# A change to a kernel

A Trainium2 kernel in raw Bass for eight cores. Each change is traced through the code before it is run; then its result is given, and at the end why.

## The inputs

From the reference program:

~~~python
kernel_name = 'mk_sandwich_d1_jaxref_1024_84814b'
def setup_inputs(seed: int = 0):
    np.random.seed(seed)
    _w = jnp.asarray
    def _L0_attn_setup():
        import jax, jax.numpy as jnp
        import numpy as np
        HIDDEN = 1024
        HEADS = 16
        HEAD_DIM = HIDDEN // HEADS
        SCALE = HEAD_DIM ** (-0.5)
        EPS = 1e-06
        key = jax.random.key(seed)
        k1, k2, k3, k4, k5 = jax.random.split(key, 5)
        B, S = (2, 2048)
        std = HIDDEN ** (-0.5)
        return {'x': jax.random.normal(k1, (B, S, HIDDEN), dtype=jnp.float32), 'Wq': jax.random.normal(k2, (HIDDEN, HIDDEN), dtype=jnp.float32) * std, 'Wk': jax.random.normal(k3, (HIDDEN, HIDDEN), dtype=jnp.float32) * std, 'Wv': jax.random.normal(k4, (HIDDEN, HIDDEN), dtype=jnp.float32) * std, 'Wo': jax.random.normal(k5, (HIDDEN, HIDDEN), dtype=jnp.float32) * std}
    _L0_attn_in = _L0_attn_setup()
    def _L0_ffn_setup():
        import jax, jax.numpy as jnp
        import numpy as np
        D_IN, D_HID = (1024, 4096)
        def _ternary(key, shape):
            return jax.random.randint(key, shape, -1, 2).astype(jnp.float32)
        def _tlin(x, w, s):
            return jnp.einsum('bsi,oi->bso', x, w) * s
        key = jax.random.key(seed)
        ks = jax.random.split(key, 12)
        inv = lambda fan: 1.0 / np.sqrt(fan).astype(np.float32)
        return {'x': jax.random.normal(ks[0], (4, 2048, D_IN), dtype=jnp.float32), 'w1_w': _ternary(ks[1], (D_HID, D_IN)), 'w1_s': jax.random.uniform(ks[2], (D_HID,), dtype=jnp.float32) * inv(D_IN), 'w2_w': _ternary(ks[3], (D_HID, D_IN)), 'w2_s': jax.random.uniform(ks[4], (D_HID,), dtype=jnp.float32) * inv(D_IN), 'h1_w': _ternary(ks[5], (D_HID, D_HID)), 'h1_s': jax.random.uniform(ks[6], (D_HID,), dtype=jnp.float32) * inv(D_HID), 'h2_w': _ternary(ks[7], (D_HID, D_HID)), 'h2_s': jax.random.uniform(ks[8], (D_HID,), dtype=jnp.float32) * inv(D_HID), 'w3_w': _ternary(ks[9], (D_IN, D_HID)), 'w3_s': jax.random.uniform(ks[10], (D_IN,), dtype=jnp.float32) * inv(D_HID)}
    _L0_ffn_in = _L0_ffn_setup()
    _d = {
        "L0_attn_x": _L0_attn_in["x"],
        "L0_attn_Wq": _L0_attn_in["Wq"],
        "L0_attn_Wk": _L0_attn_in["Wk"],
        "L0_attn_Wv": _L0_attn_in["Wv"],
        "L0_attn_Wo": _L0_attn_in["Wo"],
        "L0_ffn_w1_w": _L0_ffn_in["w1_w"],
        "L0_ffn_w1_s": _L0_ffn_in["w1_s"],
        "L0_ffn_w2_w": _L0_ffn_in["w2_w"],
        "L0_ffn_w2_s": _L0_ffn_in["w2_s"],
        "L0_ffn_h1_w": _L0_ffn_in["h1_w"],
        "L0_ffn_h1_s": _L0_ffn_in["h1_s"],
        "L0_ffn_h2_w": _L0_ffn_in["h2_w"],
        "L0_ffn_h2_s": _L0_ffn_in["h2_s"],
        "L0_ffn_w3_w": _L0_ffn_in["w3_w"],
        "L0_ffn_w3_s": _L0_ffn_in["w3_s"],
    }
    _x0 = _d["L0_attn_x"]
    _d["L0_attn_x"] = jax.random.normal(jax.random.fold_in(jax.random.key(seed), 1), (2, 8192, 1024), dtype=_x0.dtype)
    del _x0
    return _d
~~~

## The kernel

This version passes the check below. Parts that the changes do not touch are left out, as marked.

~~~python
import numpy as np
from contextlib import ExitStack
import concourse.bass as bass
import concourse.mybir as mybir
from concourse.bass_utils import run_bass_kernel_spmd
F32 = mybir.dt.float32
BF16 = mybir.dt.bfloat16
AF = mybir.ActivationFunctionType
ALU = mybir.AluOpType
D, NH, DH, NCD, DHID, NCH = 1024, 16, 64, 8, 4096, 32
S_ALL, T_OWN = 8192, 2048
QT = 512
NQT = T_OWN // QT
BLK = 512
NBLK = S_ALL // BLK
NKC = S_ALL // 128
CK = 1024
NCK = S_ALL // CK
EPS_LN = 1e-5
EPS_ATT = 1e-6
ATT_SCALE = DH ** -0.5
INV_SQRT2 = 0.7071067811865476
WO0, W12_0, H1_0, H2_0, W3_0, NWB = 0, 2, 18, 50, 82, 90
ENGS = ("pe", "act", "dve", "sy", "gp")
class Item:
    def __init__(self, cost, fn, blk=None, last=False):
        self.w, self.fn, self.blk, self.last = cost, fn, blk, last
class Builder:
    def __init__(self):
        self.nc = bass.Bass("TRN2", target_bir_lowering=False)
        self.ctx = ExitStack()
        self.streams = {e: [] for e in ENGS}
        self.sems, self.cnt = {}, {}
        self.waited = {e: {} for e in ENGS}
    def sem(self, name):
        self.sems[name] = self.ctx.enter_context(self.nc.semaphore(name))
        self.cnt[name] = 0
        return name
    def emit(self, eng, fn, waits=(), inc=None, n=1):
        need = {}
        for s, v in waits:
            if v > self.waited[eng].get(s, 0):
                need[s] = max(v, need.get(s, 0))
        self.waited[eng].update(need)
        wl = [(self.sems[s], v) for s, v in need.items()]
        if inc is None:
            inc = eng
        self.cnt[inc] += n
        h = self.sems[inc]
        def closure(e, fn=fn, wl=wl, h=h, n=n):
            for hw, v in wl:
                e.wait_ge(hw, v)
            fn(e).then_inc(h, n)
        self.streams[eng].append(closure)
        return (inc, self.cnt[inc])
    def dma(self, eng, dst, src, sem, waits=()):
        return self.emit(eng, lambda e: e.dma_start(dst, src), waits, inc=sem, n=16)
    def act(self, out, in_, func, waits, **more):
        return self.emit("act", lambda e: e.activation(out, in_, func, **more), waits)
    def now(self, *engs):
        return [(s, self.cnt[s]) for s in engs if self.cnt[s] > 0]
    def put_off(self, ticks, fn):
        if ticks:
            self.steps.append((self.ticks + ticks, fn))
        else:
            fn()
    def tick(self):
        self.ticks += 1
        due = [fn for t, fn in self.steps if t <= self.ticks]
        self.steps = [(t, fn) for t, fn in self.steps if t > self.ticks]
        for fn in due:
            fn()
    def place(self, name, cols, dtype, off_kb, parts=128):
        off = int(off_kb * 1024)
        t = self.nc.alloc_sbuf_tensor_at(name, [parts, cols], dtype, offset=self.base + off)
        return t
    def tensors(self):
        nc = self.nc
        def din(n, s):
            return nc.dram_tensor(n, s, F32, kind="ExternalInput").ap()
# ... lines 81 to 88 left out
        self.out = nc.dram_tensor("out", [NQT, NCD, 128, QT], F32, kind="ExternalOutput").ap()
        self.K_sc = nc.dram_tensor("K_sc", [NCD, 128, S_ALL], BF16).ap()
        self.V_sc = nc.dram_tensor("V_sc", [NCD, 128, S_ALL], BF16).ap()
        self.Q_sc = nc.dram_tensor("Q_sc", [NQT, NCD, 128, QT], BF16).ap()
        self.y1_sc = nc.dram_tensor("y1_sc", [NQT, NCD, 128, QT], F32).ap()
        self.slab = self.ctx.enter_context(nc.sbuf_tensor("slab", [128, 207 * 1024], mybir.dt.uint8))
        self.base = nc.sbuf_base - 207 * 1024
        P = self.place
# ... lines 97 to 109 left out
        small = o
        def sm(name, cols, dtype=F32):
            nonlocal small
            t = P(name, cols, dtype, small)
            small += -(-cols * (4 if dtype == F32 else 2) // 32) * 32 / 1024
            return t
        self.onesb = sm("onesb", 128, BF16)
        self.onesf = sm("onesf", 128)
        self.idt = sm("idt", 128)
        self.rk, self.rv = sm("rk", NKC), sm("rv", NKC)
        self.s1b, self.s2b = sm("s1b", NCH), sm("s2b", NCH)
        self.hs1b, self.hs2b = sm("hs1b", NCH), sm("hs2b", NCH)
        self.he1, self.he2 = sm("he1", NCH), sm("he2", NCH)
        self.hh1, self.hh2 = sm("hh1", NCH), sm("hh2", NCH)
        self.s3b = sm("s3b", 8)
        self.epsl = sm("epsl", 8)
        self.mva = sm("mva", 2 * NKC)
        self.bns = [sm(f"bns{i}", 12) for i in range(2)]
        self.dg = [sm(f"dg{i}", 128) for i in range(2)]
        o = 43.0
        assert small <= o, small
        b = o
        self.wf = {}
        self.wbf = {n: P(n + "b", NCD * D, BF16, b + 16 * i) for i, n in enumerate(("wq", "wk", "wv"))}
        self.xTb = [P(f"xTb{i}", NCD * BLK, BF16, b + 48 + 8 * i) for i in range(2)]
        self.xrb = [P(f"xrb{i}", D, F32, b + 64 + 4 * i) for i in range(2)]
        self.kblk = [P(f"kblk{i}", NCD * BLK, BF16, b + 72 + 8 * i) for i in range(2)]
        self.vblk = [P(f"vblk{i}", NCD * BLK, BF16, b + 88 + 8 * i) for i in range(2)]
        self.oacc = P("oacc", NCD * QT, F32, b + 104)
        self.rsacc = P("rsacc", NCD // 2 * 1024, F32, b + 120)
        self.rs64 = P("rs64", NCD // 2 * QT, F32, b + 136)
        self.q0 = P("q0", NCD * QT, BF16, b + 152)
        self.qst = [P("qst0", QT, BF16, b + 160), P("qst1", QT, BF16, b + 163)]
        self.Rb = [P("Rb0", QT, F32, b + 161), P("Rb1", QT, F32, 24)]
        self.stgB = P("stgB", NCD * D, F32, b + 88)
        self.stgA = P("stgA", NCD * D, F32, b + 120)
        self.io = [P(f"io{i}", QT, F32, b + 2 * i) for i in range(4)]
        self.y1b = P("y1b", NCD * QT, BF16, b + 8)
        self.ln2 = P("ln2", NCD * QT, BF16, b + 8)
        self.wring = [P(f"wring{i}", 4096, BF16, b + 16 + 8 * i) for i in range(3)]
        self.tmp = [P(f"tmp{i}", QT, F32, b + 40 + 2 * i) for i in range(4)]
        self.asq = P("asq", NCD * 2 * QT, BF16, b + 48)
        self.y1 = P("y1", NCD * QT, F32, b + 48)
        self.kring = [P(f"kring{i}", CK, BF16, b + 64 + 2 * i) for i in range(4)]
        self.fb1 = P("fb1", NCH * QT, BF16, b + 72)
        self.fb2 = P("fb2", NCH * QT, BF16, b + 104)
        self.f = P("f", NCD * QT, BF16, b + 104)
        self.fsq = P("fsq", NCD * QT, BF16, b + 112)
        self.tmp += [P(f"tmp{i}", QT, F32, b + 136 + 2 * (i - 4)) for i in (4, 5)]
        self.y1sq = [P(f"y1sq{i}", QT, BF16, b + (140 + i if i < 4 else 156 + i)) for i in range(NCD)]
        self.vring = [P(f"vring{i}", CK, BF16, b + 144 + 2 * i) for i in range(4)]
        self.lnm = [P(f"lnm{i}", QT, F32, b + 152 + 2 * i) for i in range(2)]
        self.lnr = [P(f"lnr{i}", QT, F32, b + 156 + 2 * i) for i in range(2)]
        self.rsx = P("rsx", QT, F32, b + 154)
        self.xs = [P(f"xs{i}", QT, F32, b + (64 if i < 4 else 136) + 2 * i) for i in range(NCD)]
        self.qst8 = [P(f"qst8_{i}", QT, BF16, 12 + i) for i in range(8)]
        ps = lambda n, c: self.ctx.enter_context(nc.psum_tensor(n, [128, c], F32))
        self.psS = ps("psS", 2048)
        self.psO = ps("psO", 512)
        self.psF = [ps(f"psF{i}", 512) for i in range(3)]
    def semaphores(self):
        names = ["pe", "act", "dve", "gp", "ld_c", "ld_wf0", "ld_wf1", "ld_wf2", "ld_wf3", "ld_wv0", "ld_wv1", "ld_wv2",
                 "ld_wv3", "ld_wq0", "ld_wq1", "ld_wq2", "ld_wq3",
                 "ld_x0", "ld_x1", "ld_r0", "ld_r1", "ld_w0", "ld_w1", "ld_w2",
                 "ld_k0", "ld_k1", "ld_k2", "ld_k3", "ld_v0", "ld_v1", "ld_v2", "ld_v3", "ld_q0", "ld_q1",
                 "ld_i0", "ld_i1", "ld_i2", "ld_i3", "st_k0", "st_k1", "st_v0", "st_v1", "st_q0", "st_q1", "st_q2", "st_q3", "st_q4", "st_q5", "st_q6", "st_q7", "st_y",
                 "st_o0", "st_o1", "st_o2", "st_o3", "st_e0", "st_e1", "st_e2", "st_e3", "st_e4", "st_e5"]
        for s in names:
            self.sem(s)
    def bank(self):
        i = self.fq.pop(0)
        return i, self.f_free[i]
    def give(self, i, waits):
        self.f_free[i] = list(waits)
        self.fq.append(i)
    def tslot(self):
        i = self.tn % 6
        self.tn += 1
        return i, self.t_free[i]
    def start(self):
        E = self.emit
        self.fq, self.f_free = [0, 1, 2], [[], [], []]
        E("gp", lambda e: e.memset(self.onesb[:], 1.0))
        E("gp", lambda e: e.memset(self.onesf[:], 1.0))
        self.ones_ok = [E("gp", lambda e: e.memset(self.epsl[:], EPS_LN))]
        self.xfree = [[], []]
        self.load_x(0)
        toks = {}
        quarter = [slice(i * 2 * D, (i + 1) * 2 * D) for i in range(4)]
        toks["wk"] = [self.dma("sy", self.stgA[:, sl], self.wqkv["wk"][:, sl], f"ld_wf{i}")
                      for i, sl in enumerate(quarter)]
        self.rfree = [[], []]
        self.xr_tok = {}
        for t in range(2):
            self.load_r(t)
        toks["wv"] = [self.dma("sy", self.stgB[:, sl], self.wqkv["wv"][:, sl], f"ld_wv{i}")
                      for i, sl in enumerate(quarter)]
        for src, dst in ((self.s1, self.s1b), (self.s2, self.s2b), (self.hs1, self.hs1b),
                         (self.hs2, self.hs2b), (self.ident, self.idt)):
            self.dma("sy", dst[:], src, "ld_c")
        self.c_ok = [self.dma("sy", self.s3b[:], self.s3, "ld_c")]
        self.w_ok["wk"] = self.fold(self.stgA, self.wbf["wk"], toks["wk"], 0)
        for t in range(2):
            self.stats_tile(t)
        toks["wq"] = [self.dma("sy", self.stgA[:, sl], self.wqkv["wq"][:, sl], f"ld_wq{i}", self.w_ok["wk"])
                      for i, sl in enumerate(quarter)]
        self.load_x(1, toks["wv"][-1:])
        items = self.proj_items(0)
# ... lines 218 to 259 left out
    def load_x(self, b, waits=()):
        p = b % 2
        src = self.xT[b if b < NBLK else b - NBLK + 2]
        self.xtok[b] = self.dma("gp", self.xTb[p][:], src, f"ld_x{p}", self.xfree[p] + list(waits))
    def load_r(self, t):
        p = t % 2
        self.xr_tok[t] = self.dma("sy", self.xrb[p][:], self.xr[t], f"ld_r{p}", self.rfree[p])
    def stats_tile(self, t):
        p = t % 2
        E = self.emit
        for h in range(2):
            E("dve", lambda e, h=h: e.bn_stats(self.bns[p][:, h * 6:h * 6 + 6],
                                               self.xrb[p][:, h * 512:h * 512 + 512]), [self.xr_tok[t]])
        self.rfree[p] = self.now("dve")
        if t + 2 < NKC:
            self.load_r(t + 2)
        self.var_ok = E("dve", lambda e: e.bn_aggr(self.mva[:, 2 * t:2 * t + 2], self.bns[p][:, 0:12]),
                        self.now("dve"))
    def stats_rows(self, t0, t1):
        var = bass.AP(self.mva, 2 * t0 + 1, [[2 * NKC, 128], [2, t1 - t0]])
        a = self.act(self.rv[:, t0:t1], var, AF.Ln, [self.var_ok] + self.ones_ok, bias=self.epsl[:, 0:1])
        a = self.act(self.rv[:, t0:t1], self.rv[:, t0:t1], AF.Exp, [a], scale=-0.5)
        d = self.emit("dve", lambda e: e.tensor_scalar_mul(self.rk[:, t0:t1], self.rv[:, t0:t1], ATT_SCALE), [a])
        for t in range(t0, t1):
            self.r_ok[t] = [a, d]
    def proj_items(self, pos):
        E = self.emit
        p = pos % 2
        b = pos if pos < NBLK else pos - NBLK + 2
        items = []
        x = self.xTb[p]
        def k_item(oc):
            bk, fw = self.bank()
            def mm(e):
                for ic in range(NCD):
                    i = e.matmul(self.psF[bk][:], self.wbf["wk"][:, ic * D + oc * 128: ic * D + oc * 128 + 128],
                                 x[:, ic * BLK:(ic + 1) * BLK], start=(ic == 0), stop=(ic == NCD - 1))
                return i
            t = E("pe", mm, [self.xtok[pos], self.w_ok["wk"][oc // 2]] + fw)
            kb = self.kblk[p][:, oc * BLK:(oc + 1) * BLK]
            if pos == 0:
                d = self.act(kb, self.psF[bk][:], AF.Copy, [t])
            else:
                d = E("dve", lambda e: e.tensor_copy(kb, self.psF[bk][:]), [t] + self.kfree[p])
# ... lines 304 to 312 left out
            def mm(e):
                for ic in range(NCD):
                    i = e.matmul(self.psF[bk][:], x[:, ic * BLK + tk * 128: ic * BLK + tk * 128 + 128],
                                 self.wbf["wv"][:, ic * D + oh * 512: ic * D + oh * 512 + 512],
                                 start=(ic == 0), stop=(ic == NCD - 1))
                return i
# ... lines 319 to 332 left out
        def r_diag(j):
            tg = b * 4 + j
            i = j % 2
            rst[j] = E("dve", lambda e: e.tensor_scalar_mul(self.dg[i][:], self.idt[:], self.rv[:, tg:tg + 1]),
                       self.c_ok + self.r_ok[tg] + self.dg_free[i])
        def r_mm(j, fw):
            i, bk = j % 2, rst["bk"]
            t = E("pe", lambda e: e.matmul(self.psF[bk][:, j * 128:(j + 1) * 128], self.onesf[:], self.dg[i][:],
                                           start=True, stop=True), [rst[j]] + self.ones_ok + fw)
            self.dg_free[i] = [t]
            return t
        def r_a():
            r_diag(0)
            r_diag(1)
        def r_b():
            rst["bk"], fw = self.bank()
            r_mm(0, fw)
            r_mm(1, fw)
            r_diag(2)
            r_diag(3)
        def r_c():
            r_mm(2, [])
            t = r_mm(3, [])
            a = self.act(Rb[:], self.psF[rst["bk"]][:], AF.Copy, [t] + self.rb_free[pos % 2])
            self.give(rst["bk"], [a])
            self.rb_ok[pos % 2] = [a]
        def q_item(oc):
            bk, fw = self.bank()
            def mm(e):
                for ic in range(NCD):
                    i = e.matmul(self.psF[bk][:], self.wbf["wq"][:, ic * D + oc * 128: ic * D + oc * 128 + 128],
                                 x[:, ic * BLK:(ic + 1) * BLK], start=(ic == 0), stop=(ic == NCD - 1))
                return i
# ... lines 366 to 392 left out
    def x_done(self, b):
        self.xfree[b % 2] = self.now("pe")
        if b + 2 < NBLK + 2:
            self.load_x(b + 2)
    def att_batch(self, kt, koff, k_w, vt, voff, v_w, q_ap, q_w, kcg, first, last, add, done, evac=None,
                  rs=None):
        E = self.emit
# ... lines 400 to 404 left out
            def mm(e, j=j):
                for h in range(2):
                    i = e.matmul(self.psS[:, j * 1024 + h * 512: j * 1024 + h * 512 + 512],
                                 kt[h * 64:h * 64 + 64, koff + j * 128: koff + j * 128 + 128],
                                 q_ap[h * 64:h * 64 + 64], start=True, stop=True)
                return i
# ... lines 411 to 448 left out
    def att_close(self):
        prev, self.pend = self.pend, None
        if prev is not None:
            prev()
    def adds(self, dst, fresh):
        def add(wt, sig):
            E = self.emit
            if fresh:
                return E("dve", lambda e: e.tensor_tensor(dst, wt[:, 0:1024], wt[:, 1024:2048], ALU.add),
                         [sig[1]] + self.acc_w)
            d = E("dve", lambda e: e.tensor_tensor(dst, dst, wt[:, 0:1024], ALU.add), [sig[0]] + self.now("dve"))
            return E("dve", lambda e: e.tensor_tensor(dst, dst, wt[:, 1024:2048], ALU.add), [sig[1], d])
        return add
    def normalise(self, hp, sums, s_w, o_src, o_w, more=None):
        E = self.emit
        st = {}
        def high():
            st["a"] = self.act(self.rhi[:], sums, AF.Copy, s_w + self.rh_free)
        def low():
            st["d"] = E("dve", lambda e: e.tensor_tensor(self.rlo[:], sums, self.rhi[:], ALU.subtract),
                        [st["a"]] + self.rh_free)
            self.acc_w = [st["a"], st["d"]]
        def total():
            bk, fw = self.bank()
            def mm(e):
                for h in range(2):
                    for s, r in enumerate((self.rhi, self.rlo)):
                        i = e.matmul(self.psF[bk][h * 64:h * 64 + 64, :], self.onesb[:, 0:64],
                                     r[:, h * 512:h * 512 + 512], start=(s == 0), stop=(s == 1))
                return i
            t = E("pe", mm, [st["a"], st["d"]] + fw)
            self.rh_free = [t]
            if more is None:
                r = E("dve", lambda e: e.tensor_scalar_add(self.rec[:], self.psF[bk][:], EPS_ATT),
                      [t] + self.rec_free)
            else:
                r = E("dve", lambda e: e.scalar_tensor_tensor(self.rec[:], self.psF[bk][:], EPS_ATT, more,
                                                              ALU.add, ALU.add), [t] + self.rec_free)
            self.give(bk, [r])
            st["r"] = r
        def divide():
            r = E("dve", lambda e: e.reciprocal(self.rec[:], self.rec[:]), [st["r"]])
            r = E("dve", lambda e: e.tensor_mul(self.obuf[:, hp * QT:(hp + 1) * QT], o_src, self.rec[:]),
                  [r] + o_w + self.ob_free)
            self.rec_free = [r]
            self.otmp_free = [r]
            self.ob_ok = [r]
            self.n_norm += 1
        for k, fn in enumerate((high, low, total, divide)):
            self.put_off(k + 1, fn)
    def att0_block(self, b):
        E = self.emit
        p = b % 2
        end = b == NBLK - 1
        for hp in range(NCD):
            on_pe = hp % 2 == 1
            dst = (self.rs64[:, hp // 2 * QT:(hp // 2 + 1) * QT] if on_pe else
                   self.rsacc[:, hp // 2 * 1024:(hp // 2 + 1) * 1024])
            o = self.oacc[:, hp * QT:(hp + 1) * QT]
            def plus(s, ps, t):
                if b == 0:
                    return E("dve", lambda e: e.tensor_copy(s, ps[:]), [t] + self.acc_w)
                return E("dve", lambda e: e.tensor_tensor(s, s, ps[:], ALU.add), [t])
            def evac(t, hp=hp, dst=dst, on_pe=on_pe, o=o, plus=plus):
                if end:
                    finish(t, hp, dst, on_pe, o, plus)
                    return
                self.o_free = [plus(o, self.psO, t)]
                if on_pe:
                    self.give(self.rs_bank, [plus(dst, self.psF[self.rs_bank], t)])
                if hp == NCD - 1:
                    self.vfree[p] = [t, self.v_st[b]]
            def done(t, d, hp=hp):
                if d is not None:
                    self.rs_tok[hp] = [d]
# ... lines 524 to 526 left out
                    def mm(e):
                        for h in range(2):
                            for s, r in enumerate((self.rhi, self.rlo)):
                                i = e.matmul(self.psF[bk][h * 64:h * 64 + 64, :], self.onesb[:, 0:64],
                                             r[:, h * 512:h * 512 + 512], start=False, stop=(s == 1))
                        return i
# ... lines 533 to 562 left out
    def chunk_order(self):
        for q in range(1, NQT):
            for hp in range(NCD):
                for ck in range(NCK):
                    yield q, hp, ck
# ... lines 568 to 580 left out
    def load_q(self, n):
        if n >= (NQT - 1) * NCD:
            return
        q, hp = 1 + n // NCD, n % NCD
        self.q_tok[n] = self.dma("sy", self.qring[n % 2][:], self.Q_sc[q, hp], f"ld_q{n % 2}",
                                 self.qr_free[n % 2] + sum(self.qst_free, []))
# ... lines 587 to 622 left out
    def load_w(self):
        if not self.w_order or not self.w_slots:
            return
        blk = self.w_order.pop(0)
        s = self.w_slots.pop(0)
        t = self.dma("gp", self.wring[s][:], self.wb[blk[1]], f"ld_w{s}", self.wr_free[s])
        self.w_at[blk] = (s, t)
    def w_use(self, blk):
        s, t = self.w_at[blk]
        return self.wring[s], [t]
    def w_done(self, blk):
        s, _ = self.w_at.pop(blk)
        self.wr_free[s] = self.now("pe")
        self.w_slots.append(s)
        self.load_w()
    def ln_items(self, a_of, sq_of, ready, k, lag, load):
        E = self.emit
        def sums():
            b0, w0 = self.bank()
            b1, w1 = self.bank()
            def mm(src, bk):
                def fn(e):
                    for c in range(NCD):
                        i = e.matmul(self.psF[bk][:], self.onesb[:], src(c), start=(c == 0), stop=(c == NCD - 1))
                    return i
                return fn
            t0 = E("pe", mm(a_of, b0), ready() + w0)
            t1 = E("pe", mm(sq_of, b1), ready() + w1)
            self.ln_pe = [t1]
            m, r = self.lnm[k], self.lnr[k]
            self.ln_ok[k] = None
            st = {}
            def small():
                d = E("dve", lambda e: e.tensor_scalar_mul(m[:], self.psF[b0][:], 1.0 / D), [t0] + self.mr_free[k])
                self.give(b0, [d])
                d = E("dve", lambda e: e.tensor_mul(r[:], m[:], m[:]), [d])
                d = E("dve", lambda e: e.scalar_tensor_tensor(r[:], self.psF[b1][:], 1.0 / D, r[:],
                                                              ALU.mult, ALU.subtract), [t1, d])
                self.give(b1, [d])
                st["d"] = d
            def rstd():
                a = self.act(r[:], r[:], AF.Ln, [st["d"]], bias=self.epsl[:, 0:1])
                a = self.act(r[:], r[:], AF.Exp, [a], scale=-0.5)
                self.ln_ok[k] = [a, st["d"]]
            self.put_off(lag[0], small)
            self.put_off(lag[1], rstd)
            load()
        def all_steps():
            while self.ln_ok[k] is None:
                self.tick()
        self.ln_ready[k] = all_steps
        return [Item(16, sums)]
    def chain_items(self, q):
        E = self.emit
        items = []
        A = lambda c: self.asq[:, c * 1024: c * 1024 + 512]
        SQ = lambda c: self.asq[:, c * 1024 + 512: c * 1024 + 1024]
        xt_of = {}
# ... lines 681 to 683 left out
        def load_all():
            for c in range(NCD):
                xt_of[c] = self.dma("sy", self.xs[c][:], self.xT[q, :, c * QT:(c + 1) * QT],
                                    f"ld_{'kv'[c // 4]}{c % 4}", self.kr_free[c % 4] + self.vr_free[c % 4])
        def load(c):
            if c < NCD and not end:
                i = c % 4
                xt_of[c] = self.dma("sy", self.io[i][:], self.xT[q, :, c * QT:(c + 1) * QT], f"ld_i{i}",
                                    self.io_free[i])
        def wo_item(oc):
            assert self.n_norm == NCD * (q + 1), (q, self.n_norm)
            blk = (q, WO0 + oc // 4)
            wt, ww = self.w_use(blk)
            bk, fw = self.bank()
            def mm(e):
                for ic in range(NCD):
                    i = e.matmul(self.psF[bk][:], wt[:, (oc % 4) * 1024 + ic * 128:(oc % 4) * 1024 + ic * 128 + 128],
                                 self.obuf[:, ic * QT:(ic + 1) * QT], start=(ic == 0), stop=(ic == NCD - 1))
                return i
            t = E("pe", mm, ww + self.ob_ok + fw)
            if oc == 0 and end:
                load_all()
            if oc % 4 == 3:
                self.w_done(blk)
            def out():
                a = self.act(A(oc), self.psF[bk][:], AF.Copy, [t] + self.asq_free)
                a = self.act(SQ(oc), self.psF[bk][:], AF.Square, [t])
                self.give(bk, [a])
                self.a_ok = [a]
            self.put_off(lag[0], out)
            if oc == NCD - 1:
                self.ob_free = [t]
        for oc in range(NCD):
            items.append(Item(8, lambda oc=oc: wo_item(oc), (q, WO0 + oc // 4), oc % 4 == 3))
        items += self.ln_items(A, SQ, lambda: self.a_ok, 0, lag, lambda: [load(c) for c in range(4)])
        def y_item(c):
            i = c % 4
            if c == 0:
                self.ln_ready[0]()
            xt = xt_of[c]
            ts, tw = self.tslot()
            tt = self.tmp[ts]
            y = self.y1[:, c * QT:(c + 1) * QT]
            d = E("dve", lambda e: e.tensor_sub(tt[:], A(c), self.lnm[0][:]), self.ln_ok[0] + tw)
            d = E("dve", lambda e: e.tensor_mul(tt[:], tt[:], self.lnr[0][:]), [d])
            d = E("dve", lambda e: e.tensor_add(y, tt[:], xs(c)[:]), [d, xt] + self.ln_pe)
            self.t_free[ts] = [d]
            self.io_free[i] = [d]
            self.mr_free[0] = [d]
            load(c + 4)
            self.y_st = d if end else self.dma("sy", self.y1_sc[q, c], y, "st_y", [d])
            def copies():
                a = self.act(self.y1b[:, c * QT:(c + 1) * QT], y, AF.Copy, [d] + self.w12_pe)
                a = self.act(self.y1sq[c][:], y, AF.Square, [d])
                self.y_ok[c] = [a]
            if c == 0:
                self.y_ok = {}
            self.put_off(lag[1], copies)
        for c in range(NCD):
            items.append(Item(0, lambda c=c: y_item(c)))
        def all_y():
            while len(self.y_ok) < NCD:
                self.tick()
            return self.y_ok[NCD - 1]
        items += self.ln_items(lambda c: self.y1b[:, c * QT:(c + 1) * QT],
                               lambda c: self.y1sq[c][:], all_y, 0, lag, lambda: None)
        def l_item(c):
            if c == 0:
                self.ln_ready[0]()
            ts, tw = self.tslot()
            tt = self.tmp[ts]
            d = E("dve", lambda e: e.tensor_sub(tt[:], self.y1[:, c * QT:(c + 1) * QT], self.lnm[0][:]),
                  self.ln_ok[0] + tw)
            d = E("dve", lambda e: e.tensor_mul(self.ln2[:, c * QT:(c + 1) * QT], tt[:], self.lnr[0][:]),
                  [d] + self.ln_pe)
            self.t_free[ts] = [d]
            self.mr_free[0] = [d]
            self.l_ok = [d]
            self.asq_free = [d, self.y_st]
            self.y_all[q] = [self.y_st]
        for c in range(NCD):
            items.append(Item(0, lambda c=c: l_item(c)))
        return items
    def w12_items(self, q):
        E = self.emit
        def item(oc):
            blk = (q, W12_0 + oc // 2)
            wt, ww = self.w_use(blk)
            off = (oc % 2) * 2048
            bks = [self.bank(), self.bank()]
            toks = []
            for k in range(2):
                def mm(e, k=k):
                    for ic in range(NCD):
                        i = e.matmul(self.psF[bks[k][0]][:],
                                     wt[:, off + k * 1024 + ic * 128: off + k * 1024 + ic * 128 + 128],
                                     self.ln2[:, ic * QT:(ic + 1) * QT], start=(ic == 0), stop=(ic == NCD - 1))
                    return i
                toks.append(E("pe", mm, ww + self.l_ok + bks[k][1]))
            if oc % 2 == 1:
                self.w_done(blk)
            s, sw = self.tslot()
            u, uw = self.tslot()
            ba, bb = bks[0][0], bks[1][0]
            a = self.act(self.tmp[s][:], self.psF[ba][:], AF.Sigmoid, [toks[0]] + sw, scale=self.s1b[:, oc:oc + 1])
            d = E("dve", lambda e: e.scalar_tensor_tensor(self.tmp[u][:], self.psF[ba][:], self.s1b[:, oc:oc + 1],
                                                          self.tmp[s][:], ALU.mult, ALU.mult), [a] + uw)
            self.t_free[s] = [d]
            self.give(ba, [d])
            d = E("dve", lambda e: e.scalar_tensor_tensor(
                self.fb1[:, oc * QT:(oc + 1) * QT], self.psF[bb][:], self.s2b[:, oc:oc + 1], self.tmp[u][:],
                ALU.mult, ALU.mult), [toks[1], d] + self.fb1_free)
            self.t_free[u] = [d]
            self.give(bb, [d])
            self.fb1_tok[oc] = [d]
            self.w12_pe = [toks[1]]
        return [Item(6, lambda oc=oc: item(oc), (q, W12_0 + oc // 2), oc % 2 == 1) for oc in range(NCH)]
    def h_items(self, q, which):
        E = self.emit
        base, src, dst, he, hh = ((H1_0, self.fb1, self.fb2, self.he1, self.hh1) if which == 1 else
                                  (H2_0, self.fb2, self.fb1, self.he2, self.hh2))
        items = []
# ... lines 806 to 813 left out
            def mm(e):
                for ic in range(part * 8, part * 8 + 8):
                    i = e.matmul(self.psF[bk][:], wt[:, ic * 128:(ic + 1) * 128], src[:, ic * QT:(ic + 1) * QT],
                                 start=(ic == 0), stop=(ic == NCH - 1))
                return i
# ... lines 819 to 823 left out
            def erf():
                s, sw = self.tslot()
                a = self.act(self.tmp[s][:], self.psF[bk][:], AF.Erf, [t] + sw, scale=he[:, oc:oc + 1])
                hold["s"], hold["a"] = s, a
            def product():
                s, (u, uw) = hold["s"], self.tslot()
                d = E("dve", lambda e: e.scalar_tensor_tensor(self.tmp[u][:], self.tmp[s][:], 1.0, self.psF[bk][:],
                                                              ALU.add, ALU.mult), [hold["a"]] + uw)
                self.t_free[s] = [d]
                self.give(bk, [d])
                hold["u"], hold["d"] = u, d
            def scaled():
                u = hold["u"]
                w = self.fin_w if which == 1 else []
                a = self.act(dst[:, oc * QT:(oc + 1) * QT], self.tmp[u][:], AF.Copy, [hold["d"]] + w,
                             scale=hh[:, oc:oc + 1])
                self.t_free[u] = [a]
                (self.fb2_tok if which == 1 else self.fb1_tok)[oc] = [a]
# ... lines 842 to 847 left out
    def w3_items(self, q):
        E = self.emit
        items = []
# ... lines 851 to 858 left out
            def mm(e):
                for ic in range(part * 8, part * 8 + 8):
                    i = e.matmul(self.psF[bk][:], wt[:, ic * 128:(ic + 1) * 128], self.fb1[:, ic * QT:(ic + 1) * QT],
                                 start=(ic == 0), stop=(ic == NCH - 1))
                return i
# ... lines 864 to 871 left out
            def out():
                a = self.act(self.f[:, oc * QT:(oc + 1) * QT], self.psF[bk][:], AF.Copy, [t],
                             scale=self.s3b[:, oc:oc + 1])
                a = self.act(self.fsq[:, oc * QT:(oc + 1) * QT], self.psF[bk][:], AF.Square, [t],
                             scale=self.s3b[:, oc:oc + 1])
                self.give(bk, [a])
                self.f_ok = self.f_tok[oc] = [a]
# ... lines 879 to 883 left out
    def final_items(self, q):
        E = self.emit
        F = lambda c: self.f[:, c * QT:(c + 1) * QT]
        yt_of = {}
        end = q == NQT - 1
        def load(c):
            if c < NCD and not end:
                yt_of[c] = self.dma("sy", self.io[c % 4][:], self.y1_sc[q, c], f"ld_i{c % 4}",
                                    self.io_free[c % 4] + self.y_all[q])
        items = self.ln_items(F, lambda c: self.fsq[:, c * QT:(c + 1) * QT], lambda: self.f_ok, 1, (0, 1),
                              lambda: [load(c) for c in range(4)])
# ... lines 895 to 913 left out
    def end_items(self, q):
        E = self.emit
        F = lambda c: self.f[:, c * QT:(c + 1) * QT]
        Y = lambda c: self.y1[:, c * QT:(c + 1) * QT]
        st = {}
        def sums(c):
            if c == 0:
                st["b0"], w0 = self.bank()
                st["b1"], w1 = self.bank()
            else:
                w0 = w1 = []
            while c not in self.f_tok:
                self.tick()
            for b, src, w in ((st["b0"], self.f, w0), (st["b1"], self.fsq, w1)):
                t = E("pe", lambda e, b=b, src=src: e.matmul(
                    self.psF[b][:], self.onesb[:], src[:, c * QT:(c + 1) * QT], start=(c == 0), stop=(c == NCD - 1)),
                    self.f_tok[c] + w)
            st["t"] = t
        def rest():
            sums(NCD - 1)
            m, r, mr = self.lnm[1], self.lnr[1], self.lnm[0]
            b0, b1, t = self.psF[st["b0"]], self.psF[st["b1"]], st["t"]
            self.act(self.bns[0][:, 0:1], self.epsl[:, 0:1], AF.Ln, self.now("dve"))
            a = self.act(r[:], b0[:], AF.Square, [t] + self.mr_free[1], scale=1.0 / D)
            d = E("dve", lambda e: e.scalar_tensor_tensor(r[:], b1[:], 1.0 / D, r[:], ALU.mult, ALU.subtract), [t, a])
            d0 = E("dve", lambda e: e.tensor_scalar_mul(m[:], b0[:], 1.0 / D), [t, a] + self.mr_free[1])
            a = self.act(r[:], r[:], AF.Ln, [d], bias=self.epsl[:, 0:1])
            a = self.act(r[:], r[:], AF.Exp, [a], scale=-0.5)
            d = E("dve", lambda e: e.tensor_mul(mr[:], m[:], r[:]), [a, d0] + self.mr_free[0])
            for c in range(NCD):
                g = E("gp", lambda e, c=c: e.tensor_tensor(Y(c), Y(c), mr[:], ALU.subtract), [d] + self.y_all[q])
                ts, tw = self.tslot()
                tt = self.tmp[ts]
                v = E("dve", lambda e, c=c, tt=tt: e.tensor_mul(tt[:], F(c), r[:]), [a] + tw)
                o = E("dve", lambda e, c=c, tt=tt: e.tensor_add(tt[:], tt[:], Y(c)), [v, g])
                self.t_free[ts] = [self.dma("sy", self.out[q, c], tt[:], f"st_e{ts}", [o])]
        return [Item(0, lambda c=c: sums(c)) for c in range(NCD - 1)] + [Item(0, rest)]
    def merge(self, items, att, n):
        alike = not any(i.w for i in items)
        total = len(items) if alike else sum(i.w for i in items)
        done = made = 0
        for it in items:
            it.fn()
            done += 1 if alike else it.w
            while made < n * done // total:
                next(att)
                made += 1
            self.tick()
    def build(self):
        self.tensors()
        self.semaphores()
        self.xtok, self.k_ok, self.v_ok, self.k_st, self.v_st = {}, {}, {}, {}, {}
        self.r_ok = {}
        self.pend, self.steps, self.ticks = None, [], 0
        self.ln_ready = [None, None]
        self.wn = self.tn = self.idn = self.n_norm = 0
        self.s_free, self.w_free, self.o_free = [[], []], [[], [], []], []
        self.t_free = [[] for _ in range(6)]
# ... lines 972 to 974 left out
        self.rb_ok, self.rb_free = [[], []], [[], []]
# ... lines 976 to 1024 left out
        spans = []
        cur = []
        for q in range(NQT):
            cur += self.mix(self.w12_items(q), last[q - 1] if q else [], 2) + self.h_items(q, 1)
            h2, w3 = self.h_items(q, 2), self.w3_items(q)
            if q == NQT - 1:
                end = self.end_items(q)
                cur += h2 + w3[:7]
                for c in range(NCD - 1):
                    cur += [end[c]] + w3[7 + 4 * c:11 + 4 * c]
                cur += [end[-1]]
                break
            wo, ln_a, ys, ln_b, ls = self.parts(chain[q + 1])
            cur += h2[:92]
            spans.append(cur)
            for it in h2[100:] + w3[:24]:
                it.w = 3
            cur = h2[92:100] + wo[:4] + h2[100:104] + wo[4:] + h2[104:112] + ln_a
            cur += self.mix(h2[112:], ys, 2) + w3[:3] + ln_b + self.mix(w3[3:22], ls, 2) + w3[22:]
        spans.append(cur)
        order = []
        for it in chain[0] + sum(spans, []):
            if it.blk is not None and it.blk not in order:
                order.append(it.blk)
        self.w_order = order
        for _ in range(3):
            self.load_w()
        self.merge(kept[0][3:] + kept[1][3:], self.att0_block(NBLK - 1), 16)
# ... lines 1053 to 1056 left out
        p0 = self.now("pe", "act", "dve") + [self.k_st[NBLK - 1], self.k_st[NBLK - 2],
                                             self.v_st[NBLK - 1], self.v_st[NBLK - 2]] + sum(self.qst_free, [])
        self.asq_free = list(p0)
        self.t_free = [list(p0) for _ in range(6)]
        self.io_free = [list(p0) for _ in range(4)]
        self.mr_free = [list(p0), list(p0)]
        self.fb1_free, self.fin_w, self.w12_pe = list(p0), list(p0), list(p0)
        self.ln_ok = [[], []]
        self.y_all, self.fb1_tok, self.fb2_tok = {}, {}, {}
        self.acc_w = list(p0)
        wo, ln_a, ys, ln_b, ls = self.parts(chain[0])
# ... lines 1068 to 1076 left out
    def parts(self, chain):
        return chain[:8], chain[8:9], chain[9:17], chain[17:18], chain[18:]
    def mix(self, main, side, lead):
        out = list(main[:lead])
        n, k = len(main) - lead, 0
        for i, it in enumerate(main[lead:]):
            out.append(it)
            while k < len(side) * (i + 1) // n:
                out.append(side[k])
                k += 1
        return out
    def realize(self):
        fin = [(self.sems[s], v) for s, v in self.fin]
        with self.nc.Block() as blk:
            @blk.tensor
            def _(t):
                for fn in self.streams["pe"]:
                    fn(t)
            @blk.scalar
            def _(s):
                for fn in self.streams["act"]:
                    fn(s)
            @blk.vector
            def _(v):
                for fn in self.streams["dve"]:
                    fn(v)
            @blk.sync
            def _(sy):
                for fn in self.streams["sy"]:
                    fn(sy)
                for h, v in fin:
                    sy.wait_ge(h, v)
            @blk.gpsimd
            def _(g):
                for fn in self.streams["gp"]:
                    fn(g)
        self.ctx.close()
        return self.nc
def build():
    b = Builder()
    b.build()
    return b.realize()
def lay_weights(inputs):
    f32 = lambda n: np.asarray(inputs[n], np.float32)
    def proj(W):
        return np.ascontiguousarray(W.T.reshape(NCD, 128, D).transpose(1, 0, 2).reshape(128, NCD * D))
    def blocks(W, nic, noc):
        return W.T.reshape(nic, 128, noc, 128).transpose(2, 1, 0, 3).reshape(noc, 128, nic * 128)
    wo = blocks(f32("L0_attn_Wo"), NCD, NCD)
# ... lines 1126 to 1155 left out
def kernel(**inputs):
    nc = build()
    maps = lay_inputs(inputs)
    res = run_bass_kernel_spmd(nc, maps, core_ids=list(range(8)))
    out = np.empty((2, S_ALL, D), np.float32)
    for c in range(8):
        b, q = c // 4, c % 4
        o = np.asarray(res.results[c]["out"], np.float32)
        out[b, q * T_OWN:(q + 1) * T_OWN] = o.transpose(0, 3, 1, 2).reshape(T_OWN, D)
    return out
~~~

## The check

Each version is built for the chip and then run in the instruction-level simulator with its race detector on. The run must end, and the outputs must be finite and agree with the reference within bounds. A version can fail by a data race, a semaphore race, a deadlock, NaN or inf, wrong values, a read of memory that it has not written, or a refusal by the build. The simulator fills memory that was never written with NaN and refuses most reads of bytes that still belong to an earlier tile.

## Change 1, to the kernel above

~~~diff
--- before.py
+++ after.py
@@ -124,6 +124,7 @@
         self.s3b = sm("s3b", 8)
         self.epsl = sm("epsl", 8)
         self.mva = sm("mva", 2 * NKC)
+        self.half = sm("half", 8)
         self.bns = [sm(f"bns{i}", 12) for i in range(2)]
         self.dg = [sm(f"dg{i}", 128) for i in range(2)]
         o = 43.0
@@ -144,6 +145,7 @@
         self.stgB = P("stgB", NCD * D, F32, b + 88)
         self.stgA = P("stgA", NCD * D, F32, b + 120)
         self.io = [P(f"io{i}", QT, F32, b + 2 * i) for i in range(4)]
+        self.io_all = P("io_all", 4 * QT, F32, b)
         self.y1b = P("y1b", NCD * QT, BF16, b + 8)
         self.ln2 = P("ln2", NCD * QT, BF16, b + 8)
         self.wring = [P(f"wring{i}", 4096, BF16, b + 16 + 8 * i) for i in range(3)]
@@ -162,6 +164,7 @@
         self.lnr = [P(f"lnr{i}", QT, F32, b + 156 + 2 * i) for i in range(2)]
         self.rsx = P("rsx", QT, F32, b + 154)
         self.xs = [P(f"xs{i}", QT, F32, b + (64 if i < 4 else 136) + 2 * i) for i in range(NCD)]
+        self.pair = P("pair", 2 * QT, F32, 24)
         self.qst8 = [P(f"qst8_{i}", QT, BF16, 12 + i) for i in range(8)]
         ps = lambda n, c: self.ctx.enter_context(nc.psum_tensor(n, [128, c], F32))
         self.psS = ps("psS", 2048)
@@ -173,7 +176,7 @@
                  "ld_x0", "ld_x1", "ld_r0", "ld_r1", "ld_w0", "ld_w1", "ld_w2",
                  "ld_k0", "ld_k1", "ld_k2", "ld_k3", "ld_v0", "ld_v1", "ld_v2", "ld_v3", "ld_q0", "ld_q1",
                  "ld_i0", "ld_i1", "ld_i2", "ld_i3", "st_k0", "st_k1", "st_v0", "st_v1", "st_q0", "st_q1", "st_q2", "st_q3", "st_q4", "st_q5", "st_q6", "st_q7", "st_y",
-                 "st_o0", "st_o1", "st_o2", "st_o3", "st_e0", "st_e1", "st_e2", "st_e3", "st_e4", "st_e5"]
+                 "st_o0", "st_o1", "st_o2", "st_o3", "st_e0", "st_e1", "st_e2", "st_e3"]
         for s in names:
             self.sem(s)
     def bank(self):
@@ -191,6 +194,7 @@
         self.fq, self.f_free = [0, 1, 2], [[], [], []]
         E("gp", lambda e: e.memset(self.onesb[:], 1.0))
         E("gp", lambda e: e.memset(self.onesf[:], 1.0))
+        E("gp", lambda e: e.memset(self.half[:], -0.5))
         self.ones_ok = [E("gp", lambda e: e.memset(self.epsl[:], EPS_LN))]
         self.xfree = [[], []]
         self.load_x(0)
@@ -277,11 +281,12 @@
                         self.now("dve"))
     def stats_rows(self, t0, t1):
         var = bass.AP(self.mva, 2 * t0 + 1, [[2 * NKC, 128], [2, t1 - t0]])
-        a = self.act(self.rv[:, t0:t1], var, AF.Ln, [self.var_ok] + self.ones_ok, bias=self.epsl[:, 0:1])
-        a = self.act(self.rv[:, t0:t1], self.rv[:, t0:t1], AF.Exp, [a], scale=-0.5)
-        d = self.emit("dve", lambda e: e.tensor_scalar_mul(self.rk[:, t0:t1], self.rv[:, t0:t1], ATT_SCALE), [a])
+        rows, rk = self.rv[:, t0:t1], self.rk[:, t0:t1]
+        d = self.emit("dve", lambda e: e.tensor_scalar_add(rows, var, EPS_LN), [self.var_ok])
+        g = self.emit("gp", lambda e: e.tensor_tensor(rows, rows, self.half[:, 0:t1 - t0], ALU.pow), [d])
+        g = self.emit("gp", lambda e: e.tensor_scalar_mul(rk, rows, ATT_SCALE), [g])
         for t in range(t0, t1):
-            self.r_ok[t] = [a, d]
+            self.r_ok[t] = [g]
     def proj_items(self, pos):
         E = self.emit
         p = pos % 2
@@ -494,8 +499,8 @@
             self.otmp_free = [r]
             self.ob_ok = [r]
             self.n_norm += 1
-        for k, fn in enumerate((high, low, total, divide)):
-            self.put_off(k + 1, fn)
+        for k, fn in ((1, high), (2, low), (4, total), (5, divide)):
+            self.put_off(k, fn)
     def att0_block(self, b):
         E = self.emit
         p = b % 2
@@ -716,6 +721,47 @@
         for oc in range(NCD):
             items.append(Item(8, lambda oc=oc: wo_item(oc), (q, WO0 + oc // 4), oc % 4 == 3))
         items += self.ln_items(A, SQ, lambda: self.a_ok, 0, lag, lambda: [load(c) for c in range(4)])
+        twice = lambda x: bass.AP(x, 0, [[QT, 128], [0, 2], [1, QT]])
+        two = lambda x, c, n: bass.AP(x, c * QT, [[n * QT, 128], [QT, 2], [1, QT]])
+        def y_pair(c):
+            if c % 2:
+                return
+            if c == 0:
+                self.ln_ready[0]()
+                self.y_ok = {}
+            i = c % 4
+            tt, y = two(self.pair, 0, 2), two(self.y1, c, NCD)
+            a2 = bass.AP(self.asq, c * 2 * QT, [[NCD * 2 * QT, 128], [2 * QT, 2], [1, QT]])
+            x2 = two(self.io_all, i, 4)
+            d = E("dve", lambda e: e.tensor_tensor(tt, a2, twice(self.lnm[0]), ALU.subtract),
+                  self.ln_ok[0] + self.rec_free + self.otmp_free + self.rb_free[1])
+            d = E("dve", lambda e: e.tensor_tensor(tt, tt, twice(self.lnr[0]), ALU.mult), [d])
+            d = E("dve", lambda e: e.tensor_tensor(y, tt, x2, ALU.add), [d, xt_of[c], xt_of[c + 1]] + self.ln_pe)
+            self.rec_free = self.otmp_free = [d]
+            self.io_free[i] = self.io_free[i + 1] = [d]
+            self.mr_free[0] = [d]
+            for j in (c, c + 1):
+                yj = self.y1[:, j * QT:(j + 1) * QT]
+                load(j + 4)
+                self.y_st = self.dma("sy", self.y1_sc[q, j], yj, "st_y", [d])
+                a = self.act(self.y1b[:, j * QT:(j + 1) * QT], yj, AF.Copy, [d] + self.w12_pe)
+                a = self.act(self.y1sq[j][:], yj, AF.Square, [d])
+                self.y_ok[j] = [a]
+        def l_pair(c):
+            if c % 2:
+                return
+            if c == 0:
+                self.ln_ready[0]()
+            tt = two(self.pair, 0, 2)
+            d = E("dve", lambda e: e.tensor_tensor(tt, two(self.y1, c, NCD), twice(self.lnm[0]), ALU.subtract),
+                  self.ln_ok[0] + self.rec_free)
+            d = E("dve", lambda e: e.tensor_tensor(two(self.ln2, c, NCD), tt, twice(self.lnr[0]), ALU.mult),
+                  [d] + self.ln_pe)
+            self.rec_free = self.otmp_free = [d]
+            self.mr_free[0] = [d]
+            self.l_ok = [d]
+            self.asq_free = [d, self.y_st]
+            self.y_all[q] = [self.y_st]
         def y_item(c):
             i = c % 4
             if c == 0:
@@ -740,7 +786,7 @@
                 self.y_ok = {}
             self.put_off(lag[1], copies)
         for c in range(NCD):
-            items.append(Item(0, lambda c=c: y_item(c)))
+            items.append(Item(0, lambda c=c: y_item(c) if q else y_pair(c)))
         def all_y():
             while len(self.y_ok) < NCD:
                 self.tick()
@@ -762,7 +808,7 @@
             self.asq_free = [d, self.y_st]
             self.y_all[q] = [self.y_st]
         for c in range(NCD):
-            items.append(Item(0, lambda c=c: l_item(c)))
+            items.append(Item(0, lambda c=c: l_item(c) if q else l_pair(c)))
         return items
     def w12_items(self, q):
         E = self.emit
@@ -931,7 +977,7 @@
             st["t"] = t
         def rest():
             sums(NCD - 1)
-            m, r, mr = self.lnm[1], self.lnr[1], self.lnm[0]
+            m, r = self.lnm[1], self.lnr[1]
             b0, b1, t = self.psF[st["b0"]], self.psF[st["b1"]], st["t"]
             self.act(self.bns[0][:, 0:1], self.epsl[:, 0:1], AF.Ln, self.now("dve"))
             a = self.act(r[:], b0[:], AF.Square, [t] + self.mr_free[1], scale=1.0 / D)
@@ -939,14 +985,18 @@
             d0 = E("dve", lambda e: e.tensor_scalar_mul(m[:], b0[:], 1.0 / D), [t, a] + self.mr_free[1])
             a = self.act(r[:], r[:], AF.Ln, [d], bias=self.epsl[:, 0:1])
             a = self.act(r[:], r[:], AF.Exp, [a], scale=-0.5)
-            d = E("dve", lambda e: e.tensor_mul(mr[:], m[:], r[:]), [a, d0] + self.mr_free[0])
-            for c in range(NCD):
-                g = E("gp", lambda e, c=c: e.tensor_tensor(Y(c), Y(c), mr[:], ALU.subtract), [d] + self.y_all[q])
-                ts, tw = self.tslot()
-                tt = self.tmp[ts]
-                v = E("dve", lambda e, c=c, tt=tt: e.tensor_mul(tt[:], F(c), r[:]), [a] + tw)
-                o = E("dve", lambda e, c=c, tt=tt: e.tensor_add(tt[:], tt[:], Y(c)), [v, g])
-                self.t_free[ts] = [self.dma("sy", self.out[q, c], tt[:], f"st_e{ts}", [o])]
+            twice = lambda x: bass.AP(x, 0, [[QT, 128], [0, 2], [1, QT]])
+            two = lambda x, c, n: bass.AP(x, c * QT, [[n, 128], [QT, 2], [1, QT]])
+            tt = two(self.pair, 0, 2 * QT)
+            o = self.rec_free + self.otmp_free
+            for c in range(0, NCD, 2):
+                f, y = two(self.f, c, NCD * QT), two(self.y1, c, NCD * QT)
+                d = E("dve", lambda e, f=f: e.tensor_tensor(tt, f, twice(m), ALU.subtract), [d0] + list(o))
+                d = E("dve", lambda e: e.tensor_tensor(tt, tt, twice(r), ALU.mult), [d, a])
+                d = E("dve", lambda e, y=y: e.tensor_tensor(y, tt, y, ALU.add), [d] + self.y_all[q])
+                o = [d]
+                for i in (c, c + 1):
+                    self.dma("sy", self.out[q, i], Y(i), f"st_e{i % 4}", [d])
         return [Item(0, lambda c=c: sums(c)) for c in range(NCD - 1)] + [Item(0, rest)]
     def merge(self, items, att, n):
         alike = not any(i.w for i in items)
@@ -1039,8 +1089,8 @@
             spans.append(cur)
             for it in h2[100:] + w3[:24]:
                 it.w = 3
-            cur = h2[92:100] + wo[:4] + h2[100:104] + wo[4:] + h2[104:112] + ln_a
-            cur += self.mix(h2[112:], ys, 2) + w3[:3] + ln_b + self.mix(w3[3:22], ls, 2) + w3[22:]
+            cur = h2[92:100] + wo[:4] + h2[100:104] + wo[4:] + h2[104:110] + ln_a
+            cur += self.mix(h2[110:], ys, 2) + w3[:6] + ln_b + self.mix(w3[6:25], ls, 2) + w3[25:]
         spans.append(cur)
         order = []
         for it in chain[0] + sum(spans, []):
~~~

### Trace

1. Hunks in order.
- `half`: new small tensor, [128,8] fp32.
- `io_all`: new name over `io0..3`, at b, 2048 fp32.
- `pair`: new tensor at 24 KiB, 1024 fp32.
- Semaphores `st_e4`, `st_e5` removed.
- `start`: gp memset of `half` to -0.5.
- `stats_rows`: Ln/Exp on act replaced by dve add, gp `ALU.pow`, gp mul; `r_ok` becomes `[g]`.
- `normalise`: delays of `total` and `divide` go to 4 and 5.
- `y_pair`, `l_pair`: new, used for q = 0; touch `pair`, `asq`, `lnm[0]`, `lnr[0]`, `io_all`, `y1`, `y1b`, `y1sq`, `ln2`, `st_y`.
- `rest`: new pair loop over `pair`, `f`, `y1`; stores on `st_e0..3`.
- `build`: item order moved.

2. Space of `half`. 8 × 4 = 32 bytes are added to `small`. The starting `o` is left out, so the total against `o = 43.0` cannot be formed.

3. Who writes `io_all`? `place` calls `alloc_sbuf_tensor_at(name, ...)` once per name. `io[i]` sits at b + 2i KiB, 512 fp32 = 2 KiB each: 43–45, 45–47, 47–49, 49–51 KiB. `io_all` is `4 * QT` fp32 = 8 KiB at b: 43–51 KiB, a separate tensor over the same bytes. The name `io_all` appears in the diff twice: its placement and `x2 = two(self.io_all, i, 4)`. The writer of those bytes is `load`: `self.dma("sy", self.io[i][:], self.xT[q, :, c * QT:(c + 1) * QT], f"ld_i{i}", self.io_free[i])`, destination `io[i]`. The diff adds no write under `io_all`, and since the name is new, no left-out line can write it.

4. The read, by trips, q = 0 (`end` false for the first tile as `final_items` defines it; its definition in `chain_items` is left out).
- c = 0: i = 0, offset 0, pattern [[2048,128],[512,2],[1,512]], elements 0–1023, bytes of `io0` and `io1`. Waits `xt_of[0]`, `xt_of[1]`, the `ld_i0`, `ld_i1` completions of `load(0)`, `load(1)`.
- c = 2: i = 2, elements 1024–2047, `io2`, `io3`.
- c = 4: i = 0; `load(4)`, `load(5)` were issued in trip c = 0 after `io_free[0] = io_free[1] = [d]`.
- c = 6: i = 2; `load(6)`, `load(7)` from trip c = 2; `load(8..11)` do nothing as c ≥ NCD.
The ordering is closed by those waits and the indices pick the right columns. Ownership is not: at the third instruction of trip c = 0, `tensor_tensor(y, tt, x2, ALU.add)` reads through `io_all` bytes last written as `io0` and `io1`. The simulator refuses such a read of bytes that belong to another tile. This read happens on every schedule.

5. Do other aliases in the printed lines read across names? `y1b`/`ln2` share b + 8, `asq`/`y1` share b + 48, `f`/`fb2` share b + 104. Each reader there uses the name that was written: `copies` writes `y1b` and the sums read `y1b`; `y_item` writes `y1` and `l_item` reads `y1`. So `io_all` is the one printed name read without a write of its own.

6. `pair`, 24–28 KiB. It overlaps `Rb1` (24–26 KiB); what else lies there (`rec`, `otmp`, as the waits suggest) is placed in left-out lines. First access in `y_pair` is the write `tensor_tensor(tt, a2, twice(self.lnm[0]), ALU.subtract)`, waiting on `rec_free + otmp_free + rb_free[1]`. Then `tt` is read under `pair`, with `[d]` between each dve step. Afterwards `rec_free = otmp_free = [d]` holds back later writers. `total` writes `rec` after `rec_free` before `divide` reads it. Could `pair` be written between `total` and `divide`? For q = 0 `wo_item` asserts `n_norm == NCD`, so all divides are emitted first; where the next attention starts is left out.

7. The `asq`/`y1` overlap in `y_pair`. `a2` for c: offset 1024c bf16, step 1024, so A(c) at bytes 2048c..2048c+1023 and A(c+1) at 2048(c+1)... . `y` covers bytes 2048c..2048(c+2)−1, the same two chunks including their SQ halves. A(c), A(c+1) are read in the first instruction; the write of `y` waits `d` and `ln_pe`, the matmuls that read A and SQ. For c = 6, bytes 12288–16383, inside 16 KiB. A(c+2) is left intact.

8. Operand shapes. `two(self.pair, 0, 2)` has row step 1024 = the tensor's row; `two(self.y1, c, NCD)` 4096; `two(self.ln2, c, NCD)` 4096. In `rest`, n is passed as `2 * QT` and `NCD * QT`, again the rows. `twice` uses step 0 on a source only. All operands start at partition 0, SBUF, on VectorE. Later dims stay inside the row, as the Trainium skill's page SBUF — State Buffer requires.

9. `l_pair`. Trip c = 0 writes `pair` after `rec_free`, the last `y_pair` add, and reads `y1` written by `y_pair`. The write to `ln2` waits `ln_pe`, the sums that read `y1b` at the same bytes. `asq_free` and `y_all[0]` take `y_st`, count 128 on `st_y`, the full total of eight stores.

10. `stats_rows`. dve writes `rows` after `var_ok`; gp pow waits `d`; gp mul waits `g`, so the Q7 cores are ordered by semaphore. `r_ok = [g]` covers both `rv` and `rk`. The wait on `ones_ok` is gone, and the pow reads `half` with waits `[d]` only. Is the memset ordered before it? Both are on gp, each core on its own 16 partitions; the Trainium skill's GPSIMD Engine Reference names the hazard for partitions another core wrote. Whether a wait on `gp` intervenes depends on `fold` and `start`, partly left out; an indirect chain through a dve instruction waiting on a later gp token is possible. A race report here is possible and would come earlier than step 4. Whether `ALU.pow` is accepted on gp for fp32, the Trainium skill does not say. `half[:, 0:t1 - t0]` needs t1 − t0 ≤ 8; the callers are left out.

11. `normalise` delays. `rhi`/`rlo` are freed by `rh_free = [t]`, set in `total` at tick +4. A second `normalise` one to three ticks later would emit `high` with a stale `rh_free`. The spacing of calls is in left-out lines. Not decidable. The assert on `n_norm` depends on the same lines.

12. `rest`. Output becomes (f − m)·r + y, equal to the old f·r + (y − m·r). Trip c = 0 waits `d0`, `rec_free`, `otmp_free`; later trips wait `o = [d]`. `f` is covered through `t`, which waited `f_tok`. Stores: c = 0 uses `st_e0`, `st_e1`; c = 2 `st_e2`, `st_e3`; c = 4 and 6 repeat them, each ending at 32. A wait for 32 needs both DMAs whole; how `self.fin` is formed is left out. The removed gp subtraction took only its own waits with it.

13. Reordering in `build`. `h2[104:110]` + `h2[110:]` and `w3[:6]`, `w3[6:25]`, `w3[25:]` cover every item once. `ln_a` still follows all `wo`; `ln_ready` and `all_y` tick until their steps are emitted.

14. Weighing. Certain on every schedule: the read of `io_all` in `y_pair`, c = 0, of bytes last written as `io0`/`io1`. Possible and earlier: a refusal of `ALU.pow` on gp, a race on `half`; possible too, a stale `rh_free`; none follows from the printed lines alone. The forecast is a refused read of bytes that belong to another tile.

Verdict before the run: it reads memory that it has not written, or goes out of bounds (chance of passing: 10 in 100).

### Result

The version read memory that it had not written, or went out of bounds.

~~~text
RuntimeError: Attempt to read data for sbuf tensor io_all_101 (id: 65) accessed memory that's potentially conflicting with
  - io0_97 (line 75, 
~~~

## Trying a fix

Step 4 names this fault: `io_all_101` is the placement `x2` reads in `y_pair`, and `io0_97` owns the first 2 KiB of it, written by `load`. The message is cut after `line 75,`. The repair must give loads and both readers one tensor.

~~~diff
--- before.py
+++ after.py
@@ -145,6 +145,6 @@
         self.stgB = P("stgB", NCD * D, F32, b + 88)
         self.stgA = P("stgA", NCD * D, F32, b + 120)
-        self.io = [P(f"io{i}", QT, F32, b + 2 * i) for i in range(4)]
         self.io_all = P("io_all", 4 * QT, F32, b)
+        self.io = [self.io_all[:, i * QT:(i + 1) * QT] for i in range(4)]
         self.y1b = P("y1b", NCD * QT, BF16, b + 8)
         self.ln2 = P("ln2", NCD * QT, BF16, b + 8)
~~~

Every `io[i]` becomes a view of `io_all`, so `load` writes the tensor that `x2` reads, at the same bytes and with the same waits. No space or semaphore is added. The printed uses take `[:]`, which a view likely accepts as `q_ap` does. The left-out uses might need a tensor handle. A write of `pair` between `total` and `divide`, over `rec`, is the main fault that may have been hidden. Chance of passing: 76 in 100.

The patched version passed the check.

The run confirms that one name for writer and reader ends the refusal; the patched version was not run on a chip. Instructions, addresses and waits stay as they were, so the patch only satisfies the check's ownership rule and gives up nothing of the change. "both readers" and the forecast's `pair` "over `rec`" rest on left-out lines, the `xs` of `y_item` and the placement of `rec`. The printed lines show no other place to mend.

## Why change 1 failed

The rule comes from the check: most reads of bytes that still belong to another tile are refused, whatever waits precede them. Before the change `load` wrote the same buffers, but no second name read what it had put there. By the code the read waits on `xt_of[c]` and `xt_of[c + 1]`, full DMA completions at the same addresses, so only the checker objects; neither version was run on a chip.

The trace in hindsight. The forecast was right, by the right cause. Steps 3 and 4 decided it. Step 11 is off by one: at three ticks `total` and the second `high` fall due in the same tick, and `tick` runs them in the order they were put off, `total` first, so only a call less than three ticks later would see a stale `rh_free`. Steps 2, 6, 10, 11 and 12 rested on left-out lines and said so. The patched version keeps `ALU.pow` on gp, the read of `half` waiting on `[d]` alone, the `normalise` delays 4 and 5, `pair` and the `st_e` counts. The build and simulator accept them; on a chip they were not run.

To carry over. When a change places a wider tensor over existing buffers to read several at once, check that the bytes of each read under the new name were last written under that name; making the old buffers slices of the new tensor gives writer and reader one name.
